# A change to a kernel

A Trainium2 kernel in raw Bass. Each change is traced through the code before it is run; then its result is given, and at the end why.

## The kernel

This version passes the check below. Parts that the changes do not touch are left out, as marked.

~~~python
from contextlib import ExitStack
import numpy as np
import concourse.bass as bass
from concourse import mybir
F32 = mybir.dt.float32
BF16 = mybir.dt.bfloat16
I32 = mybir.dt.int32
U32 = mybir.dt.uint32
ALU = mybir.AluOpType
ACT = mybir.ActivationFunctionType
AX = mybir.AxisListType
RMAX = bass.bass_isa.ReduceOp.max
RADD = bass.bass_isa.ReduceOp.add
P = 128
RB = 112
BPC = 4
CH = RB * BPC
EC = P
CPG = 4
GE = EC * CPG
WIN = 64
GWIN = 256
DCH = 16
TB = 2
TOK = P * TB
SLOTS = 8
# ... lines 27 to 36 left out
def wait(eng, sem, value):
    if not isinstance(value, int) or value > 0:
        eng.wait_ge(sem, value)
def hold(eng):
    eng.nop(nofuse=True)
class Chain:
    def __init__(self, eng, sem):
        self.eng, self.sem, self.base, self.n = eng, sem, 0, 0
    def begin(self, base):
        self.base, self.n = base, 0
    def step(self, instruction):
        self.n += 1
        instruction.then_inc(self.sem, 1)
        self.eng.wait_ge(self.sem, self.base + self.n)
def gnn_moe(nc, N, E, x, src, dst, W1, b1, W2, b2, gamma1, beta1, gamma2, beta2,
            rw1, rb1, rw2, rb2, ew1, eb1, ew2, eb2, ew3, eb3, out):
    D = x.shape[1]
    KH = D // P
    NX = ew1.shape[0]
    NCH, NG, NT, STRIDE = sizes(N, E)
    STRIDES = NG // STRIDE
    NPAD = NCH * CH
    NBLK = NCH * BPC
    NW = -(-NPAD // GWIN)
    WIDTH = max(NPAD, NW * GWIN)
    WMAX = NPAD - WIN
# ... lines 63 to 76 stand in the diff
    DUOS = [(a, b) for a in range(NX) for b in range(a + 1, NX)]
    NDUO = len(DUOS)
# ... lines 79 to 85 stand in the diff
    dinv_dram = nc.dram_tensor("dinv_row", (NPAD,), F32, kind="Internal").ap()
    with ExitStack() as ctx:
        def sb(name, shape, dt=F32):
            return ctx.enter_context(nc.sbuf_tensor(name, shape, dt))
        def sem(name):
            return ctx.enter_context(nc.semaphore(name))
        def sems(name, n):
            return [sem(f"{name}{i}") for i in range(n)]
        acc = sb("acc", [P, KH, WIDTH])
        dinvT = sb("dinvT", [P, WIDTH])
        tables = sb("tables", [P, 2 * max(TG * CPG, KH * 2 * CH)])
        relT = tables[:, 0:TG * CPG]
        srcT = tables[:, TG * CPG:2 * TG * CPG]
        ring = sb("ring", [P, max(SLOTS * D, 2 * BPC * (D + 8) + KH * CH)])
# ... lines 100 to 105 left out
        ident = sb("ident", [P, P])
        iota_bf = sb("iota_bf", [P, GWIN], BF16)
# ... lines 108 to 112 left out
        ln_mean = sb("ln_mean", [RB, NBLK])
# ... lines 114 to 126 left out
        ps = ctx.enter_context(nc.psum_tensor("ps", [P, 8, 512], F32))
        accflat = acc[:, :, :].rearrange("p k n -> p (k n)")
        TE = NT * GE
        dst_i = accflat[:, 0:TE].bitcast(I32).rearrange("p (t e) -> p t e", t=NT)
        src_i = accflat[:, TE:2 * TE].bitcast(I32).rearrange("p (t e) -> p t e", t=NT)
        dst_f = accflat[:, 2 * TE:3 * TE].rearrange("p (t e) -> p t e", t=NT)
        src_f = accflat[:, 3 * TE:4 * TE].rearrange("p (t e) -> p t e", t=NT)
        tmp_f = accflat[:, 4 * TE:5 * TE].rearrange("p (t e) -> p t e", t=NT)
        iota_i = accflat[:, 5 * TE:5 * TE + GWIN].bitcast(I32)
        lent = [5 * TE + GWIN]
        def lend(n_bytes):
            a = accflat[:, lent[0]:lent[0] + n_bytes // 4]
            lent[0] += n_bytes // 4
            assert lent[0] <= KH * WIDTH
            return a
# ... lines 142 to 161 stand in the diff
        lin_tmp = rbuf[:, 0, :, :].rearrange("p b f -> p (b f)")[:, 0:KH * CH].rearrange("p (k n) -> p k n", k=KH)
        y_row = [mem[0:RB, n * BPC * D:(n + 1) * BPC * D].rearrange("p (b f) -> p b f", b=BPC)
                 for mem in (ring, rows_mem) for n in range(2)]
        ybuf = [mem[:, at:at + KH * CH].rearrange("p (k n) -> p k n", k=KH) for mem, at in ((onehot_mem, 0), (rows_mem, 2 * BPC * D))]
        v_row = [buf[0:RB, u, :, :] for buf in (xbuf, rbuf) for u in range(2)]
        LATE_BLOCKS = LATE * BPC
# ... lines 168 to 174 stand in the diff
            def take(self, parts, *shape):
                n = int(np.prod(shape))
                a = self.mem[0:parts, self.at:self.at + n]
                self.at += n
                assert self.at <= self.mem.shape[1]
                if len(shape) == 1:
                    return a
                names = "abcd"[:len(shape)]
                return a.rearrange(f"p ({' '.join(names)}) -> p {' '.join(names)}", **dict(zip(names, shape)))
        ln_bias = ln_tmp[:, 1, :]
        B2 = 2 * BPC
        EA, EB = 2 * KH * D + 2 * KH + 1, KH * D + D
        old_dinv = Region(dinvT)
        x_in = [[xbuf[0:RB, 0, :, :], xbuf[0:RB, 1, :, :]], [old_dinv.take(RB, BPC, D) for _ in range(2)]]
# ... lines 189 to 233 left out
        tile_e_int = old_acc.take(1, 2, TILES).bitcast(I32)
        RANKS = 128
        def w_of(u, x, m, k, n0, n1):
            at = (0, KH * D, EA)[m] + k * D
            return we[u][x][:, at + n0:at + n1]
# ... lines 239 to 242 left out
        span_ready, span_all, flag_ready, w_ready = sem("span_ready"), sem("span_all"), sem("flag_ready"), sem("w_ready")
        edges_ready, dst_turned, dst_kept = sem("edges_ready"), sem("dst_turned"), sem("dst_kept")
        rel_ready, tables_turned, tables_ready, src_kept = sem("rel_ready"), sem("tables_turned"), sem("tables_ready"), sem("src_kept")
        dinv_in = sem("dinv_in")
# ... lines 247 to 252 stand in the diff
        row_chain = sem("row_chain")
        dve_chain = sem("dve_chain")
        got = sems("got", SLOTS)
        stage_ready, chunks_used = sem("stage_ready"), sem("chunks_used")
# ... lines 257 to 260 left out
        x_in_sem = sems("x_in", 4)
        v_ready, v_turned, v_kept = sem("v_ready"), sem("v_turned"), sem("v_kept")
        y_copied = sem("y_copied")
        stored = sems("stored", 4)
# ... lines 265 to 288 left out
        def nodes(ap, t):
            return ap[bass.ds(t * CH, CH), :].rearrange("(b p) f -> p b f", p=RB)
        def in_pairs(eng, body, last=PAIRS):
            for u in range(2):
                body(u, u)
            if last > 1:
                with eng.Fori(1, last) as i:
                    for u in range(2):
                        body(i * 2 + u, u)
        def turned_rows(q):
            return ps[0:RB, 2 * q:2 * q + 2, :].rearrange("p a (b f) -> p (a b) f", b=2)
        def in_fours(eng, body, first=0, last=NCH):
            for t in range(first, 4):
                body(t, t % 4)
            if NCH > 8:
                with eng.Fori(1, NCH // 4 - 1) as i:
                    for q in range(4):
                        body(i * 4 + q, q)
            for t in range(max(NCH - 4, 4), last):
                body(t, t % 4)
        def strides(eng, fours, end, middle=None):
            per = STRIDE // 4
            def stride(g):
                at = 0
                if isinstance(g, int) and g == 0:
                    fours(0)
                    at = 1
                for upto, then in ((per // 2, middle), (per, end)):
                    if upto > at:
                        hold(eng)
                        with eng.Fori(at, upto) as i:
                            fours(g * per + i)
                        at = upto
                    if then:
                        then(g)
            for g in range(3):
                stride(g)
# ... lines 326 to 332 stand in the diff
            return (t - u) // 2 if isinstance(t, int) else t // 2
        def routing(eng, body):
            loops = max((PAIRS - 1) // XBUFS - 1, 0)
            for i in range(-1, XBUFS - 1):
                body(i, i % XBUFS, i + 1 < PAIRS, i + 2 < PAIRS)
            if loops:
                with eng.Fori(1, loops + 1) as j:
                    for k in range(XBUFS):
                        body(j * XBUFS + k - 1, (k - 1) % XBUFS, True, True)
            for i in range(XBUFS - 1 + loops * XBUFS, PAIRS):
                body(i, i % XBUFS, i + 1 < PAIRS, i + 2 < PAIRS)
        def tiles(eng, body):
# ... lines 345 to 354 left out
        def _(sp):
# ... lines 356 to 367 left out
            sp.dma_start(w_all, w_dram.rearrange("(o n) -> o n", o=1).to_broadcast([P, NT * P])).then_inc(w_row, 16)
            def stat_load(t, u):
                wait(sp, stats_done, t - 1)
                sp.dma_start(xbuf[0:RB, u, :, :], nodes(x, t)).then_inc(stat_x_in[u], 16)
            def late_load(n):
                sp.dma_start(x_late[:, bass.ds(n * BPC, BPC), :], nodes(x, EARLY + n)).then_inc(late_in, 16)
# ... lines 374 to 379 left out
            if LATE + 1 < EARLY // 2:
                with sp.Fori(LATE + 1, EARLY // 2) as i:
                    for u in range(2):
                        stat_load(i * 2 + u, u)
            sp.wait_ge(dinv_ready, 1)
            sp.dma_start(dinv_dram.rearrange("(h l) -> h l", l=P), dg[:, :]).then_inc(dn_in, 16)
            sp.wait_ge(dn_in, 16)
            sp.dma_start(dn[:, :], dinv_dram.rearrange("(n p) -> n p", p=RB)).then_inc(dn_in, 16)
            sp.wait_ge(stats_done, EARLY)
            def v_load(t, q):
                wait(sp, v_ready, t - 3)
# ... lines 391 to 405 stand in the diff
            DINV_STEP = 2 * STRIDE * CPG // NCH
            def dinv_load(t):
                wait(sp, chunks_used, t * DINV_STEP)
                sp.dma_start(dinvT[:, bass.ds(t * CH, CH)], dinv_row[:, bass.ds(t * CH, CH)].to_broadcast([P, CH])).then_inc(dinv_in, 16)
            sp.wait_ge(v_turned, NCH)
            dinv_load(0)
            with sp.Fori(1, NCH) as t:
                dinv_load(t)
            def y_store(t, q):
                sp.wait_ge(y_copied, t + 1)
                sp.dma_start(nodes(t_dram[1], t), y_row[q]).then_inc(stored[q], 16)
            in_fours(sp, y_store)
            sp.wait_ge(lin_scaled[1], NCH)
            with nc.allow_non_contiguous_dma(reason="small vectors, one feature a partition"):
                sp.dma_start(rw1_sb, rw1.rearrange("(k p) n -> p k n", p=P)).then_inc(router_in, 16)
                sp.dma_start(rb1_sb, rb1.rearrange("(p o) -> p o", o=1)).then_inc(router_in, 16)
                sp.dma_start(rw2_sb, rw2).then_inc(router_in, 16)
                sp.dma_start(rb2_sb, rb2.rearrange("(o n) -> o n", o=1).to_broadcast([RB, NX])).then_inc(router_in, 16)
            def x_load(t, q):
                wait(sp, x1_done, t - 3)
                sp.dma_start(x_in[q // 2][q % 2], nodes(x, t)).then_inc(x_in_sem[q], 16)
# ... lines 427 to 432 left out
            for e in range(NX):
# ... lines 434 to 436 left out
                sp.dma_start(wx[:, e, EA + KH * D:EA + EB], eb3[e:e + 1, :].to_broadcast([P, D])).then_inc(experts_in, 16)
            with nc.allow_non_contiguous_dma(reason="small vectors, one feature a partition"):
                for b_d, at in ((eb1, 2 * KH * D), (eb2, 2 * KH * D + KH)):
                    for k in range(KH):
                        sp.dma_start(wx[:, :, at + k], b_d[:, k * P:(k + 1) * P].rearrange("e p -> p e")).then_inc(experts_in, 16)
# ... lines 442 to 446 left out
            sp.dma_start(routed[NDUO * XR:NDUO * XR + TOK, :].rearrange(whole, b=TB), fill_flat).then_inc(filled, 16)
            for tail in tails:
                sp.dma_start(routed[bass.ds(tail, TOK), :].rearrange(whole, b=TB), fill_flat).then_inc(filled, 16)
            sp.wait_ge(filled, 16 * (NDUO + 1))
            for q in range(XBUFS):
                sp.wait_ge(routed_out[q], 16 * B2 * len(range(q, PAIRS, XBUFS)))
            def tile_load(s, u):
                wait(sp, y_biased, 3 * s - 5 if not isinstance(s, int) or s >= 2 else 0)
                hold(sp)
                at = sp.value_load(tile_at_int[0:1, bass.ds(s, 1)], min_val=0, max_val=NDUO * XR)
                sp.dma_start(tile_rows[u].rearrange("p b f -> p (b f)"),
                             routed[bass.ds(at, TOK), :].rearrange(whole, b=TB)).then_inc(rows_in[u], 16)
            sp.wait_ge(tiles_known, 2)
            in_pairs(sp, tile_load, TILES // 2)
            for u in range(2):
                sp.wait_ge(added[u], 16 * TB * TILES // 2)
        @block.gpsimd
        def _(pool):
            pool.memset(ident[:, :], 0.0).then_inc(ident_ready, 1)
            pool.iota(iota_i, pattern=[[1, GWIN]], base=0, channel_multiplier=0).then_inc(iota_ready, 1)
            pool.iota(group_i, pattern=[[P, NT]], base=0, channel_multiplier=1).then_inc(group_ready, 1)
            pool.wait_ge(ident_ready, 1)
            pool.affine_select(out=ident[:, :], in_=ident[:, :], compare_op=ALU.not_equal, fill=1.0, base=0,
                               pattern=[[-1, P]], channel_multiplier=1).then_inc(ident_ready, 1)
            pool.memset(zeros_bf, 0.0).then_inc(ident_ready, 1)
# ... lines 472 to 478 stand in the diff
                    pool.wait_ge(stored[q], 16 * (NCH // 4) * (layer + 1))
                def gather(i, u, first):
                    c0 = i * (2 * SLOTS) + u * SLOTS
                    pool.wait_ge(stage_ready, i * 2 + u + 1 + layer * STAGES)
                    for s in range(SLOTS):
                        wait(pool, chunks_used, c0 + s - SLOTS + 1 + done)
                        hold(pool)
                        pool.indirect_dma_start(
                            out=slots[:, s, :], out_offset=None, in_=t_dram[layer],
                            in_offset=bass.IndirectOffsetOnAxis(ap=idx_stage[:, u, s:s + 1], axis=0),
# ... lines 489 to 496 left out
            def keep_y(t, u):
                pool.wait_ge(y_ready, t + 1)
                hold(pool)
                pool.tensor_copy(acc[:, :, bass.ds(t * CH, CH)], ybuf[u]).then_inc(y_kept, 1)
# ... lines 501 to 503 left out
            pool.iota(iota_pb, pattern=[[RB, B2]], base=0, channel_multiplier=1).then_inc(masks_made, 1)
# ... lines 505 to 528 left out
            def put_rows(s, u):
                pool.wait_ge(y_weighted, s + 1)
                wait(pool, added[1 - u], 16 * TB * (half(s - 1, 1 - u) + 1) if not isinstance(s, int) or s > 0 else 0)
                hold(pool)
                for b in range(TB):
# ... lines 534 to 536 left out
                    pool.wait_ge(added[u], 16 * TB * half(s, u) + 16 * b + 16)
# ... lines 538 to 540 left out
        def _(act):
# ... lines 542 to 549 left out
            def row_stats(t, u):
# ... lines 551 to 566 left out
                act.activation(ln_tmp[:, 0, bass.ds(t * BPC, BPC)], ln_part[:, 2, :], ACT.Copy, scale=1.0 / D).then_inc(stats_done, 1)
            in_pairs(act, row_stats, EARLY // 2)
            act.wait_ge(root_wanted, 1)
            act.activation(dg, dg, ACT.Sqrt).then_inc(root_done, 1)
            act.wait_ge(root_wanted, 2)
            act.activation(ln_rstd[:, :], ln_tmp[:, 0, :], ACT.Sqrt).then_inc(root_done, 1)
            def v_keep(t, q):
                act.wait_ge(v_turned, t + 1)
                hold(act)
                act.activation(acc[:, :, bass.ds(t * CH, CH)], ps[:, 2 * q:2 * q + KH, 0:CH], ACT.Copy).then_inc(v_kept, 1)
            in_fours(act, v_keep)
            def aggregate(layer):
# ... lines 579 to 587 left out
                def keep_window(g, u):
                    act.wait_ge(chunks_used, (g + 1) * CPG + done)
                    wait(act, win_turned, g - 1 + layer * NG if not isinstance(g, int) or g > 1 else 0)
# ... lines 591 to 623 left out
            bad = act.value_load(bad_int[0:1, 0:1], min_val=0, max_val=1)
            aggregate(L1)
            act.wait_ge(bn_ready, 1)
            def relu(t):
                for k in range(KH):
                    part = acc[:, k, bass.ds(t * CH, CH)]
                    last = act.activation(part, part, ACT.Relu, bias=bn_sc[:, 3, k:k + 1], scale=bn_sc[:, 2, k:k + 1])
                last.then_inc(relu_done, 1)
            with act.Fori(0, NCH) as t:
                relu(t)
            aggregate(L2)
            act.wait_ge(bn_ready, 2)
# ... lines 636 to 642 stand in the diff
                    at = t * BPC + b
                    last = act.activation(xhat[u][:, b, :], x_in[par][u][:, b, :], ACT.Identity,
                                          bias=ln_bias[:, bass.ds(at, 1)], scale=ln_rstd[:, bass.ds(at, 1)])
                last.then_inc(xhat_done, 1)
            def norm_x1(p, q):
# ... lines 648 to 650 left out
                for b in range(BPC):
                    at = BPC + b
                    last = act.activation(rbuf[0:RB, 1, b, :], xrow[q][:, at, 0:D], ACT.Identity,
                                          bias=shift8[:, at:at + 1], scale=rstd8[:, at:at + 1])
# ... lines 655 to 662 left out
            def keep_xfT(t):
# ... lines 664 to 666 left out
                act.activation(xfT, ps[:, 4:4 + KH, 0:CH], ACT.Copy).then_inc(xfT_done, 1)
            def router_hidden(t):
# ... lines 669 to 671 left out
                act.activation(rhT, ps[:, 6, 0:CH], ACT.Relu, bias=rb1_sb[:, 0:1]).then_inc(rhT_done, 1)
# ... lines 673 to 708 left out
            def take_hidden(s, u, x, e):
# ... lines 710 to 715 left out
                act.activation(we[u][x][:, 0:EA].unsqueeze(1), wx[:, bass.ds(e, 1), 0:EA], ACT.Copy).then_inc(expert_a, 1)
            def take_last(s, u, x, e):
# ... lines 718 to 721 left out
                act.activation(we[u][x][:, EA:EA + EB].unsqueeze(1), wx[:, bass.ds(e, 1), EA:EA + EB], ACT.Copy).then_inc(expert_b, 1)
# ... lines 723 to 727 left out
            def hidden(layer, s, u, x):
# ... lines 729 to 735 left out
                act.activation(hT[x][:, 0, :], ps[:, 1 + 2 * x, 0:TOK], ACT.Relu, bias=bias).then_inc(out_sem, 1)
# ... lines 737 to 760 left out
        def _(dve):
# ... lines 762 to 764 left out
            dve.tensor_copy(iota_bf[:, :], iota_i).then_inc(iota_bf_ready, 1)
# ... lines 766 to 782 left out
            dve.tensor_reduce(flags[:, 0:1], whi[:, :], AX.X, ALU.max).then_inc(span_ready, 1)
# ... lines 784 to 789 left out
            def keep_table(table):
                for n in range(NT):
                    ng = min(P, TG - n * P)
                    turned = ps[:, n, :].rearrange("p (j g) -> p g j", j=CPG)
# ... lines 794 to 796 left out
            for n in range(NT):
                last = dve.tensor_scalar(dst_f[:, n, :], dst_f[:, n, :], wlo[:, n:n + 1], None, ALU.subtract)
            last.then_inc(rel_ready, 1)
            keep_table(dstT_i.rearrange("p (g j) -> p g j", j=CPG)).then_inc(dst_kept, 1)
            dve.wait_ge(dst_kept, 1)
# ... lines 802 to 812 stand in the diff
            first_w = w_all[:, 0:NG].rearrange("p (b g) -> p b g", g=BASE_GROUPS)[:, :, 0]
# ... lines 814 to 820 stand in the diff
                wait(dve, deg_summed, before)
                width = oh.shape[1]
                here = bass.ds(d * DCH, DCH)
                pairs = [P, DCH // 2, LOW, 2]
                dve.tensor_tensor(oh_lo[u], iota_rep[:, 0:LOW, 0:2].unsqueeze(1).to_broadcast(pairs),
                                  loT[:, here].rearrange("p (a j) -> p a j", j=2).unsqueeze(2).to_broadcast(pairs), ALU.is_equal)
# ... lines 827 to 851 stand in the diff
                step(dve.tensor_tensor(m2, st[:, :, 2], st[:, :, 5], ALU.add))
                step(dve.tensor_scalar(mean, sm, 0.5, None, ALU.mult))
# ... lines 854 to 872 stand in the diff
            dve.wait_ge(root_done, 2)
            step(dve.reciprocal(ln_rstd[:, :], ln_rstd[:, :]))
            dve.wait_ge(flag_ready, 1)
            dve.wait_ge(w_row, 48)
            bad = dve.value_load(bad_int[0:1, 0:1], min_val=0, max_val=1)
            def aggregate(run):
                def sums(at, width):
                    return acc[:, :, bass.ds(at, width)]
                def partial(u, width):
                    return ps[:, 2 * u:2 * u + KH, 0:width]
                def make_onehot(g, u):
                    for j in range(CPG):
                        last = dve.tensor_scalar(onehot[:, u, j, 0:WIN], iota_bf[:, 0:WIN],
                                                 relT[:, bass.ds(g * CPG + j, 1)], None, ALU.is_equal)
                    last.then_inc(oh_fast, 1)
                def fast(g, u):
                    dve.wait_ge(chunks_used, (g + 1) * CPG + run * GATHERS)
# ... lines 890 to 892 left out
                    dve.wait_ge(win_turned, g + 1 + run * NG)
                    wait(dve, ev_fast, g + run * NG if not isinstance(g, int) or g > 0 else 0)
                    dve.tensor_tensor(sums(w, WIN), sums(w, WIN), ps[:, 2 + u, 0:KH * WIN].rearrange("p (k w) -> p k w", k=KH),
                                      ALU.add).then_inc(ev_fast, 1)
                def general(g):
                    dve.wait_ge(rk_gen[run], g * (NW + 1) + 1)
                    hold(dve)
                    dve.tensor_copy(relk[:, :], relT[:, bass.ds(g * CPG, CPG)]).then_inc(rk_gen[run], 1)
                    with dve.Fori(0, NW) as k:
# ... lines 902 to 909 left out
                        dve.tensor_scalar(relk[:, :], relk[:, :], float(GWIN), None, ALU.subtract).then_inc(rk_gen[run], 1)
# ... lines 911 to 915 left out
                    dve.memset(marker[:, run, 2:3], 0.0).then_inc(chunks_used, CPG)
                def scale(t, bank=4):
                    dve.wait_ge(dinv_in, 16 * NCH)
# ... lines 919 to 922 left out
                    dve.tensor_tensor(lin_tmp, ps[:, bank:bank + KH, 0:CH], part, ALU.mult).then_inc(lin_scaled[run], 1)
# ... lines 924 to 938 left out
                with dve.If(bad == 0):
# ... lines 940 to 942 left out
                    dve.wait_ge(ev_fast, NG * (run + 1))
# ... lines 944 to 948 left out
                with dve.Else():
# ... lines 950 to 954 left out
                    dve.wait_ge(ev_gen[run], NG * NW + 1)
# ... lines 956 to 960 left out
                step(stats(NCH - 1, TAIL))
# ... lines 962 to 966 left out
                step(dve.reciprocal(bn_sc[:, 1, :], bn_sc[:, 0, :]))
                step(dve.tensor_tensor(bn_sc[:, 2, :], vec[:, 3 * run + 1, :], bn_sc[:, 1, :], ALU.mult))
                step(dve.tensor_tensor(bn_sc[:, 3, :], bn_mv[:, :, 0], bn_sc[:, 2, :], ALU.mult))
                dve.tensor_tensor(bn_sc[:, 3, :], vec[:, 3 * run + 2, :], bn_sc[:, 3, :], ALU.subtract).then_inc(bn_ready, 1)
            dve.wait_ge(dn_turned, 1)
# ... lines 972 to 987 stand in the diff
            def y_cols(t, u):
                dve.wait_ge(relu_done, t + 1)
                wait(dve, y_turned, t - 1)
                wait(dve, y_kept, t - 1)
                dve.tensor_tensor(ybuf[u], acc[:, :, bass.ds(t * CH, CH)],
                                  dinvT[:, bass.ds(t * CH, CH)].unsqueeze(1).to_broadcast([P, KH, CH]), ALU.mult).then_inc(y_ready, 1)
            def y_step(t, q):
                if not isinstance(t, int) or t + 1 < NCH:
                    y_cols(t + 1, (q + 1) % 2)
                dve.wait_ge(y_turned, t + 1)
                dve.wait_ge(stored[q], 16 * (NCH // 4 + t // 4))
# ... lines 999 to 1002 left out
            dve.wait_ge(y_kept, NCH)
# ... lines 1004 to 1012 left out
            dve.tensor_scalar(ln_bias, ln_bias, -1.0, None, ALU.mult).then_inc(ln_bias_ready, 1)
# ... lines 1014 to 1016 left out
            def x1_rows(t, u, par, p, q):
# ... lines 1018 to 1020 left out
                rows = ps[0:RB, 2 * u:2 * u + 2, :].rearrange("p a (b f) -> p (a b) f", b=2)
                hold(dve)
                dve.tensor_tensor(xhat[u], rows, xhat[u], ALU.add).then_inc(z_added, 1)
# ... lines 1024 to 1038 left out
            def xf_rows(p, q):
# ... lines 1040 to 1044 left out
                dve.scalar_tensor_tensor(out=shift8, in0=mean8, scalar=-1.0, in1=rstd8, op0=ALU.mult, op1=ALU.mult).then_inc(rstd_ready, 1)
# ... lines 1046 to 1075 left out
            def route2(i):
# ... lines 1077 to 1086 left out
                dve.tensor_tensor(mb_bf, across(duo_mark), duo.to_broadcast([RB, B2, NDUO]), ALU.is_equal).then_inc(mb_ready, 1)
# ... lines 1088 to 1127 left out
            dve.wait_ge(zb_done, NCH)
# ... lines 1129 to 1159 left out
            def hidden(layer, s, u, x):
# ... lines 1161 to 1167 left out
                dve.tensor_scalar(hT[x][:, 1, :], ps[:, 2 + 2 * x, 0:TOK], bias, 0.0, ALU.add, ALU.max).then_inc(out_sem, 1)
# ... lines 1169 to 1176 left out
            def keep_ids(s, u):
                dve.wait_ge(expert_a, 2 * s + 1)
                wait(dve, added[u], 16 * TB * half(s, u))
                hold(dve)
                number, first, second, best = [tile_rows[u][:, :, D + n] for n in range(4)]
# ... lines 1182 to 1194 left out
            def biases(s, u):
                rows = [yrow[u][:, b, :] for b in range(TB)]
# ... lines 1197 to 1205 left out
            def y_rows(s, u):
                rows = [yrow[u][:, b, :] for b in range(TB)]
# ... lines 1208 to 1227 left out
        def _(pe):
            def turn(out, in_, last_sem=None):
                n = in_.shape[0]
                return pe.transpose(out, in_, ident[0:n, 0:n])
            def turn_table(table, bank):
                for n in range(NT):
                    for j in range(CPG):
                        last = turn(ps[:, bank + n, j * P:(j + 1) * P], table[:, n, j * P:(j + 1) * P])
# ... lines 1236 to 1239 left out
            turn_table(src_f, NT).then_inc(dst_turned, 1)
            pe.wait_ge(rel_ready, 1)
            pe.wait_ge(dst_kept, 1)
            turn_table(dst_f, 0).then_inc(tables_turned, 1)
            pe.wait_ge(src_kept, 1)
# ... lines 1245 to 1289 stand in the diff
            bad = pe.value_load(bad_int[0:1, 0:1], min_val=0, max_val=1)
            def aggregate(run):
                done = run * GATHERS
                def product(j, s):
                    for k in range(KH):
                        last = pe.matmul(ps[:, k, 0:GWIN], slots[:, s, k * P:(k + 1) * P], onehot_gen[:, j, :],
                                         start=j == 0, stop=j == CPG - 1)
# ... lines 1297 to 1299 left out
                def turn_window(g, u):
                    pe.wait_ge(win_kept, g + 1 + run * NG)
                    wait(pe, ev_fast, g - 1 + run * NG if not isinstance(g, int) or g > 1 else 0)
# ... lines 1303 to 1306 left out
                def fast(i, q):
                    g, u = i * 4 + q, q % 2
                    pe.wait_ge(oh_fast, g + 1 + run * (NG + 2))
                    for j in range(CPG):
                        s = (q * CPG + j) % SLOTS
                        landed(s, i * 2 + (q * CPG + j) // SLOTS)
                        pe.matmul(ps[0:WIN, u, 0:D], onehot[:, u, j, 0:WIN], slots[:, s, :],
                                  start=j == 0, stop=j == CPG - 1).then_inc(chunks_used, 1)
# ... lines 1315 to 1345 left out
                def stride_middle(g):
                    if not isinstance(g, int) or g >= 2:
                        pe.wait_ge(ev_fast, g * STRIDE + run * NG)
# ... lines 1349 to 1352 left out
                with pe.If(bad == 0):
                    strides(pe, fours, stride_end, stride_middle)
                    turn_window(NG - 1, (NG - 1) % 2)
                    pe.wait_ge(ev_fast, NG * (run + 1))
                    for t in range(STRIDES - 2, NCH):
                        wait(pe, lin_scaled[run], t if t == STRIDES - 2 else t - 1)
# ... lines 1359 to 1361 left out
                with pe.Else():
                    with pe.Fori(0, NG // 2) as i:
# ... lines 1364 to 1367 left out
                    with pe.Fori(1, NCH) as t:
                        lin(t)
            pe.wait_ge(dn_in, 32)
            turn(ps[0:RB, 7, 0:NBLK], dn[:, :]).then_inc(dn_turned, 1)
            def v_turn(t, q):
                pe.wait_ge(v_ready, t + 1)
# ... lines 1374 to 1382 stand in the diff
            def y_turn(t, q):
                pe.wait_ge(y_ready, t + 1)
                wait(pe, y_copied, t - 3)
                for b in range(BPC):
                    for k in range(KH):
                        at = (b % 2) * D + k * P
                        last = turn(ps[0:RB, 2 * q + b // 2, at:at + P], ybuf[q % 2][:, k, b * RB:(b + 1) * RB])
                last.then_inc(y_turned, 1)
            in_fours(pe, y_turn)
            pe.wait_ge(y_copied, NCH)
# ... lines 1393 to 1395 left out
            def turn_z(t, u):
# ... lines 1397 to 1399 left out
                for b in range(BPC):
                    for k in range(KH):
                        at = (b % 2) * D + k * P
# ... lines 1403 to 1419 left out
            def router_logits(t, u):
# ... lines 1421 to 1423 left out
                for b in range(BPC):
                    at = (u * BPC + b) * 8
# ... lines 1426 to 1461 left out
            pe.wait_ge(run_ready, PAIRS)
# ... lines 1463 to 1472 left out
            def hidden(layer, s, u, x):
                if layer == 0:
                    pe.wait_ge(xT_done, s + 1)
                    pe.wait_ge(expert_a, 2 * s + x + 1)
                    for f in (h2_act, h2_dve):
                        wait(pe, f, 2 * s + x - 1 if not isinstance(s, int) or s > 0 else 0)
# ... lines 1479 to 1517 left out
def kernel(**inputs):
# ... lines 1519 to 1524 left out
    n_chunks, _, n_tables, _ = sizes(n_nodes, n_edges)
    pads = {"x": (n_chunks * CH, 0), "src": (n_tables * P * GE, 0), "dst": (n_tables * P * GE, -1)}
    arrays, args = {}, []
    for name in _INS:
        a = _np.ascontiguousarray(inputs[name])
        if name in pads:
            rows, fill = pads[name]
# ... lines 1532 to 1536 left out
    shape = (n_chunks * CH + P, inputs["x"].shape[1])
# ... lines 1538 to 1541 left out
~~~

## The check

Each version is built for the chip and then run in the instruction-level simulator with its race detector on. The run must end, and the outputs must be finite and agree with the reference within bounds. A version can fail by a data race, a semaphore race, a deadlock, NaN or inf, wrong values, a read of memory that it has not written, or a refusal by the build. The simulator fills memory that was never written with NaN and refuses most reads of bytes that still belong to an earlier tile. The race detector takes semaphore waits and drains, with what follows from them, as order. Queue order serves between TensorE's matmuls and transposes, except in the row-tile case below; on another engine it does not order a compute instruction's write after an earlier compute instruction's read, whatever the distance. It also counts as data races, when nothing orders them, two engines on one PSUM bank and 32-partition quadrant, reads included; two matmuls from different row tiles of one tiling mode into one bank and quadrant; and two Pool instructions in which different Q7 cores both read or both write the same 16 partitions, the cores being counted from each operand's start partition. A wait on an engine's compute instruction covers its earlier compute instructions. Most reads of SBUF or PSUM bytes last written under another tensor's name are refused, padding included.

## Change 1, to the kernel above

~~~diff
--- before.py
+++ after.py
@@ -63,14 +63,15 @@
     TG = min(NT * P, NG + 32)
     TAIL = N - (NCH - 1) * CH
     PAIRS = NCH // 2
-    LOW = P // 2
+    LOW = P // 4
     NHI = NPAD // LOW
+    HALF = NHI // 2
     DSTEPS = NG * CPG // DCH
-    DBASE = 4 if DSTEPS % 4 == 0 else 2
+    DBUF, DBASE = 4, 2
     HWIN = 12
     NBASE = DSTEPS // DBASE
     BASE_GROUPS = NG // NBASE
-    LATE = 2 * min(4, NCH // 6, WIDTH // (2 * BPC * (D + 9)))
+    LATE = 4 * min(2, NCH // 12, WIDTH // (4 * BPC * (D + 9)))
     EARLY = NCH - LATE
     ROW = D + 8
     XR = NPAD + TOK
@@ -79,7 +80,7 @@
     TILES = (NPAD + NDUO * (TOK - 1)) // TOK
     TILES += TILES % 2
     LEVELS = -(-NPAD // TOK)
-    assert D == 256 and 3 <= STRIDES <= NCH + 1 and PAIRS >= 4 and NPAD % P == 0 and NHI <= GWIN and LATE < EARLY // 2 and NHI >= 2 * HWIN and NHI % 2 == 0 and NHI // 2 <= P and 2 * (NHI + HWIN) <= 512 and DSTEPS >= 4 and NBLK <= P and NT <= 4 and 0 < TAIL <= CH and rw1.shape[1] == P and TILES <= GWIN and NX <= 8 and KH * TOK <= 512 and TB * D <= 512
+    assert D == 256 and 3 <= STRIDES <= NCH + 1 and PAIRS >= 4 and NPAD % P == 0 and NHI % 4 == 0 and HALF <= GWIN and DSTEPS % DBUF == 0 and 0 < LATE and NCH % 4 == 0 and WIDTH >= LATE * BPC * (D + 9) + 3 * BPC * D and LATE < EARLY // 2 and HALF >= 2 * HWIN and NHI // 4 <= P and NHI + HWIN <= 512 and DSTEPS >= 4 and NBLK <= P and NT <= 4 and 0 < TAIL <= CH and rw1.shape[1] == P and TILES <= GWIN and NX <= 8 and KH * TOK <= 512 and TB * D <= 512
     t_dram = [nc.dram_tensor(f"messages_{n}", (NPAD, D), F32, kind="Internal").ap() for n in (1, 2)]
     routed = nc.dram_tensor("routed_rows", (NDUO * XR + TOK, ROW), F32, kind="Internal").ap()
     w_dram = nc.dram_tensor("window_starts", (NT * P,), I32, kind="Internal").ap()
@@ -142,20 +143,20 @@
         group_i, group_f, group_lo = lend(4 * NT).bitcast(I32), lend(4 * NT), lend(4 * NT)
         dstT_i, digit_i = lend(4 * TG * CPG).bitcast(I32), lend(4 * TG * CPG).bitcast(I32)
         loT, hiT = lend(2 * TG * CPG).bitcast(BF16), lend(2 * TG * CPG).bitcast(BF16)
-        hrT = lend(2 * TG * CPG).bitcast(BF16)
+        hrT, hfT = lend(2 * TG * CPG).bitcast(BF16), lend(4 * TG * CPG)
+        highT = [hiT, hrT]
         w_all, base_i, base_f = lend(4 * NT * P).bitcast(I32), lend(4 * NBASE).bitcast(I32), lend(4 * NBASE)
         zeros_bf = lend(2 * P).bitcast(BF16)
         deg_check, deg_bad = lend(16), lend(4).bitcast(I32)
-        pair_total, parity = lend(8), lend(8)
-        iota_rep = lend(2 * max(NHI, LOW) * DCH).bitcast(BF16).rearrange("p (w j) -> p w j", j=DCH)
-        oh_lo = [lend(2 * LOW * DCH).bitcast(BF16).rearrange("p (a w j) -> p a w j", j=2, w=LOW) for _ in range(DBASE)]
-        oh_hi = [lend(2 * NHI * DCH).bitcast(BF16).rearrange("p (w j) -> p w j", j=DCH) for _ in range(2)]
-        oh_win = [oh_hi[u % 2][:, u // 2 * HWIN:(u // 2 + 1) * HWIN, :] for u in range(DBASE)]
+        iota_rep = lend(2 * HALF * DCH).bitcast(BF16).rearrange("p (w j) -> p w j", j=DCH)
+        oh_lo = [lend(2 * LOW * DCH).bitcast(BF16).rearrange("p (a w j) -> p a w j", j=2, w=LOW) for _ in range(DBUF)]
+        oh_hi = [lend(2 * HALF * DCH).bitcast(BF16).rearrange("p (w j) -> p w j", j=DCH) for _ in range(2)]
+        oh_win = [oh_hi[u % 2][:, u // 2 * HWIN:(u // 2 + 1) * HWIN, :] for u in range(DBUF)]
         rel3 = relT.rearrange("p (g j) -> p g j", j=CPG)
         src3 = srcT.bitcast(I32).rearrange("p (g j) -> p g j", j=CPG)
         srcidx = srcT.bitcast(I32)
-        dg = ring[0:NHI // 2, 0:P]
-        counted_in = ring[:, P:P + 2 * NHI].rearrange("p (j h) -> p j h", j=2)
+        dg = ring[0:NHI // 4, 0:P]
+        counted_in = ring[0:LOW, P:P + NHI]
         slots = ring[:, 0:SLOTS * D].rearrange("p (s f) -> p s f", s=SLOTS)
         onehot = onehot_mem[:, 0:2 * CPG * WIN].rearrange("p (u j w) -> p u j w", u=2, j=CPG)
         onehot_gen = onehot_mem[:, :].rearrange("p (j w) -> p j w", j=CPG)
@@ -168,7 +169,18 @@
         x_late = dinvT[0:RB, 0:LATE_BLOCKS * D].rearrange("p (b f) -> p b f", f=D)
         st_late = dinvT[0:RB, LATE_BLOCKS * D:LATE_BLOCKS * (D + 6)].rearrange("p (b s) -> p b s", s=6)
         sum_late, dif_late, m2_late = [dinvT[0:RB, LATE_BLOCKS * (D + n):LATE_BLOCKS * (D + n + 1)] for n in (6, 7, 8)]
-        v_out = [dinvT[0:RB, q * BPC * D:(q + 1) * BPC * D].rearrange("p (b f) -> p b f", b=BPC) for q in range(4)]
+        v_early = [mem[0:RB, at:at + BPC * D].rearrange("p (b f) -> p b f", b=BPC)
+                   for mem, at in [(dinvT, LATE_BLOCKS * (D + 9) + n * BPC * D) for n in range(3)] + [(ring, 0)]]
+        def v_rows_of(t, q):
+            return v_early[q] if not isinstance(t, int) or t < EARLY else x_late[:, (t - EARLY) * BPC:(t - EARLY + 1) * BPC, :]
+        def in_rows(eng, body):
+            for t in range(4):
+                body(t, t)
+            with eng.Fori(1, EARLY // 4) as i:
+                for q in range(4):
+                    body(i * 4 + q, q)
+            for t in range(EARLY, NCH):
+                body(t, t % 4)
         class Region:
             def __init__(self, mem, start=0):
                 self.mem, self.at = mem, start
@@ -247,6 +259,7 @@
         deg_onehot, deg_summed, dinv_ready = sem("deg_onehot"), sem("deg_summed"), sem("dinv_ready")
         base_ready, deg_total, deg_checked, deg_flag, deg_kept, dg_turned = [
             sem(n) for n in ("base_ready", "deg_total", "deg_checked", "deg_flag", "deg_kept", "dg_turned")]
+        high_ready = sem("high_ready")
         dn_turned, root_wanted, root_done = sem("dn_turned"), sem("root_wanted"), sem("root_done")
         stat_x_in, stats_done = sems("stat_x_in", 2), sem("stats_done")
         late_in = sem("late_in")
@@ -326,7 +339,7 @@
             if STRIDES > 3:
                 with eng.Fori(3, STRIDES) as g:
                     stride(g)
-        deg_sums = ps[:, NT, 0:2 * (NHI + HWIN)].rearrange("p (j h) -> p j h", j=2)
+        deg_sums = ps[0:LOW, NT, 0:NHI + HWIN]
         def last_banks(t):
             return 4 if t < STRIDES - 1 or (t - STRIDES) % 2 == 0 else 6
         def half(t, u):
@@ -391,15 +404,15 @@
                 sp.dma_start(v_row[q], nodes(x, t)).then_inc(x_in_sem[q], 16)
             def v_store(t, q):
                 sp.wait_ge(v_ready, t + 1)
-                sp.dma_start(nodes(t_dram[0], t), v_out[q]).then_inc(stored[q], 16)
+                sp.dma_start(nodes(t_dram[0], t), v_rows_of(t, q)).then_inc(stored[q], 16)
             for q in range(4):
                 v_load(q, q)
-            with sp.Fori(1, NCH // 4) as i:
+            with sp.Fori(1, EARLY // 4) as i:
                 for q in range(4):
                     v_store(i * 4 + q - 4, q)
                     v_load(i * 4 + q, q)
-            for q in range(4):
-                v_store(NCH - 4 + q, q)
+            for t in range(EARLY - 4, NCH):
+                v_store(t, t % 4)
             for q in range(4):
                 sp.wait_ge(stored[q], 16 * (NCH // 4))
             dinv_row = dinv_dram.rearrange("(o n) -> o n", o=1)
@@ -472,7 +485,7 @@
             pool.wait_ge(span_ready, 1)
             pool.partition_all_reduce(flags[:, 1:2], flags[:, 0:1], P, RMAX).then_inc(span_all, 1)
             pool.wait_ge(deg_total, 1)
-            pool.partition_all_reduce(deg_check[:, 1:2], deg_check[:, 0:1], P, RADD).then_inc(deg_checked, 1)
+            pool.partition_all_reduce(deg_check[0:LOW, 1:2], deg_check[0:LOW, 0:1], LOW, RADD).then_inc(deg_checked, 1)
             def gathers(layer):
                 done = layer * GATHERS
                 for q in range(4):
@@ -636,7 +649,7 @@
             act.wait_ge(router_in, 16 * NROUTER)
             act.wait_ge(ln_bias_ready, 1)
             def norm_x(t, u, par):
-                act.wait_ge(x_in_sem[par * 2 + u], 16 * (NCH // 4 + t // 4 + 1))
+                act.wait_ge(x_in_sem[par * 2 + u], 16 * (EARLY // 4 + t // 4 + 1))
                 wait(act, x1_done, t - 1)
                 hold(act)
                 for b in range(BPC):
@@ -802,11 +815,10 @@
             step(dve.tensor_scalar(digit_i, dstT_i, LOW - 1, None, ALU.bitwise_and))
             step(dve.tensor_copy(loT, digit_i))
             step(dve.tensor_scalar(digit_i, dstT_i, LOW.bit_length() - 1, None, ALU.arith_shift_right))
-            dve.tensor_copy(hiT, digit_i)
+            step(dve.tensor_copy(hfT, digit_i))
             dve.wait_ge(iota_bf_ready, 1)
             dve.wait_ge(ident_ready, 2)
-            dve.tensor_reduce(parity, ident[:, :].rearrange("p (l j) -> p j l", j=2), AX.X, ALU.add)
-            step(dve.tensor_copy(iota_rep, iota_bf[:, 0:max(NHI, LOW)].unsqueeze(2).to_broadcast([P, max(NHI, LOW), DCH])))
+            step(dve.tensor_copy(iota_rep, iota_bf[:, 0:HALF].unsqueeze(2).to_broadcast([P, HALF, DCH])))
             dve.wait_ge(tables_turned, 1)
             keep_table(rel3).then_inc(tables_ready, 1)
             dve.wait_ge(w_row, 48)
@@ -814,7 +826,7 @@
             step(dve.tensor_scalar(base_i, first_w, LOW.bit_length() - 1, None, ALU.arith_shift_right))
             step(dve.tensor_copy(base_f, base_i))
             by_base = "p (b c) -> p b c"
-            dve.tensor_tensor(hrT[:, 0:NG * CPG].rearrange(by_base, b=NBASE), hiT[:, 0:NG * CPG].rearrange(by_base, b=NBASE),
+            dve.tensor_tensor(hrT[:, 0:NG * CPG].rearrange(by_base, b=NBASE), hfT[:, 0:NG * CPG].rearrange(by_base, b=NBASE),
                               base_f.unsqueeze(2).to_broadcast([P, NBASE, DBASE * DCH]), ALU.subtract).then_inc(base_ready, 1)
             dve.wait_ge(base_ready, 1)
             def deg_step(d, u, high, oh, before):
@@ -827,25 +839,27 @@
                 dve.tensor_tensor(oh, iota_rep[:, 0:width, :],
                                   high[:, here].unsqueeze(1).to_broadcast([P, width, DCH]), ALU.is_equal).then_inc(deg_onehot, 1)
             def fast_steps(b):
-                for u in range(DBASE):
-                    d = b * DBASE + u
-                    deg_step(d, u, hrT, oh_win[u], d - DBASE + 1)
+                for u in range(DBUF):
+                    d = b * DBUF + u
+                    deg_step(d, u, hrT, oh_win[u], d - DBUF + 1)
             fast_steps(0)
-            if NBASE > 1:
-                with dve.Fori(1, NBASE) as b:
-                    fast_steps(b)
+            with dve.Fori(1, DSTEPS // DBUF) as b:
+                fast_steps(b)
             dve.wait_ge(deg_summed, DSTEPS + 1)
-            step(dve.tensor_reduce(pair_total, deg_sums, AX.X, ALU.add))
-            step(dve.tensor_tensor(pair_total, pair_total, parity, ALU.mult))
-            dve.tensor_reduce(deg_check[:, 0:1], pair_total, AX.X, ALU.add).then_inc(deg_total, 1)
+            dve.tensor_reduce(deg_check[0:LOW, 0:1], deg_sums, AX.X, ALU.add).then_inc(deg_total, 1)
             dve.wait_ge(deg_checked, 1)
-            step(dve.tensor_scalar(deg_check[:, 2:3], deg_check[:, 1:2], float(E), None, ALU.not_equal))
-            dve.tensor_copy(deg_bad, deg_check[:, 2:3]).then_inc(deg_flag, 1)
+            step(dve.tensor_scalar(deg_check[0:LOW, 2:3], deg_check[0:LOW, 1:2], float(E), None, ALU.not_equal))
+            dve.tensor_copy(deg_bad[0:LOW, :], deg_check[0:LOW, 2:3]).then_inc(deg_flag, 1)
             dve.wait_ge(deg_flag, 1)
             uncounted = dve.value_load(deg_bad[0:1, 0:1], min_val=0, max_val=1)
             with dve.If(uncounted == 1):
-                in_pairs(dve, lambda d, u: deg_step(d, u, hiT, oh_hi[u], d + DSTEPS), DSTEPS // 2)
-                dve.wait_ge(deg_summed, 2 * DSTEPS + 1)
+                dve.tensor_copy(hiT, hfT)
+                dve.tensor_scalar(hrT, hfT, -float(HALF), None, ALU.add).then_inc(high_ready, 1)
+                dve.wait_ge(high_ready, 1)
+                for h in range(2):
+                    seen = (1 + h) * DSTEPS
+                    in_pairs(dve, lambda d, u, h=h, seen=seen: deg_step(d, u, highT[h], oh_hi[u], d + seen), DSTEPS // 2)
+                dve.wait_ge(deg_summed, 3 * DSTEPS + 1)
             def mean_var(st, sm, df, m2, mean, var, step):
                 step(dve.tensor_tensor(sm, st[:, :, 1], st[:, :, 4], ALU.add))
                 step(dve.tensor_tensor(df, st[:, :, 1], st[:, :, 4], ALU.subtract))
@@ -854,19 +868,19 @@
                 step(dve.tensor_tensor(df, df, df, ALU.mult))
                 step(dve.scalar_tensor_tensor(out=m2, in0=df, scalar=D / 4.0, in1=m2, op0=ALU.mult, op1=ALU.add))
                 return dve.tensor_scalar(var, m2, 1.0 / D, EPS, ALU.mult, ALU.add)
-            dve.tensor_copy(counted_in, deg_sums[:, :, 0:NHI]).then_inc(deg_kept, 1)
+            dve.tensor_copy(counted_in, deg_sums[:, 0:NHI]).then_inc(deg_kept, 1)
             dve.wait_ge(late_in, 16 * LATE)
             for b in range(LATE_BLOCKS // 2):
                 dve.bn_stats(st_late[:, b, :], x_late[:, b, :])
             dve.wait_ge(dg_turned, 1)
-            dve.tensor_scalar(dg, ps[0:NHI // 2, NT + 1, 0:P], 1.0, None, ALU.add).then_inc(root_wanted, 1)
-            dve.wait_ge(root_done, 1)
-            dve.reciprocal(dg, dg).then_inc(dinv_ready, 1)
+            dve.tensor_scalar(dg, ps[0:NHI // 4, NT + 1, 0:P], 1.0, None, ALU.add).then_inc(root_wanted, 1)
             for b in range(LATE_BLOCKS // 2, LATE_BLOCKS):
                 last = dve.bn_stats(st_late[:, b, :], x_late[:, b, :])
             step(last)
             step(mean_var(st_late, sum_late, dif_late, m2_late, ln_mean[:, NBLK - LATE_BLOCKS:NBLK],
                           ln_tmp[:, 0, NBLK - LATE_BLOCKS:NBLK], step))
+            dve.wait_ge(root_done, 1)
+            dve.reciprocal(dg, dg).then_inc(dinv_ready, 1)
             dve.wait_ge(stats_done, EARLY)
             early = ln_tmp[:, 0, 0:NBLK - LATE_BLOCKS]
             dve.tensor_scalar(early, early, EPS, None, ALU.add).then_inc(root_wanted, 1)
@@ -972,16 +986,21 @@
             step(dve.tensor_copy(dcol[:, :], ps[0:RB, 7, 0:NBLK]))
             step(dve.tensor_tensor(dcol[:, :], dcol[:, :], ln_rstd[:, :], ALU.mult))
             def v_rows(t, q):
-                dve.wait_ge(x_in_sem[q], 16 * (t // 4 + 1))
-                wait(dve, stored[q], 16 * (t // 4))
-                wait(dve, v_turned, t - 3)
-                hold(dve)
+                rows = v_rows_of(t, q)
+                if not isinstance(t, int) or t < EARLY:
+                    dve.wait_ge(x_in_sem[q], 16 * (t // 4 + 1))
+                    wait(dve, stored[q], 16 * (t // 4))
+                    wait(dve, v_turned, t - 3)
+                    hold(dve)
+                    x_rows = v_row[q]
+                else:
+                    x_rows = rows
                 for b in range(BPC):
                     at = t * BPC + b
-                    last = dve.tensor_scalar(v_out[q][:, b, :], v_row[q][:, b, :], ln_mean[:, bass.ds(at, 1)],
+                    last = dve.tensor_scalar(rows[:, b, :], x_rows[:, b, :], ln_mean[:, bass.ds(at, 1)],
                                              dcol[:, bass.ds(at, 1)], ALU.subtract, ALU.mult)
                 last.then_inc(v_ready, 1)
-            in_fours(dve, v_rows)
+            in_rows(dve, v_rows)
             dve.wait_ge(consts_in, 16 * NCONST)
             dve.wait_ge(v_kept, NCH)
             aggregate(L1)
@@ -1245,45 +1264,44 @@
             pe.wait_ge(ident_ready, 3)
             pe.wait_ge(base_ready, 1)
             def deg_zeros(start):
-                return pe.matmul(ps[:, NT, 0:2 * (NHI + HWIN)], zeros_bf, zeros_bf[:, 0:1].to_broadcast([P, 2 * (NHI + HWIN)]),
+                return pe.matmul(deg_sums, zeros_bf[:, 0:LOW], zeros_bf[:, 0:1].to_broadcast([P, NHI + HWIN]),
                                  start=start, stop=not start)
-            def pair_product(u, j, oh, at, start, stop):
-                return pe.matmul(deg_sums[:, :, at], oh_lo[u][:, j, :, :].rearrange("p w j -> p (w j)"),
-                                 oh[:, :, 2 * j:2 * j + 2].rearrange("p w j -> p j w"), start=start, stop=stop)
+            def column_product(u, j, oh, at, start, stop):
+                return pe.matmul(deg_sums[:, at], oh_lo[u][:, j // 2, :, j % 2], oh[:, :, j], start=start, stop=stop)
             deg_zeros(True)
-            with pe.Fori(0, NBASE) as b:
-                base = pe.value_load(base_i[0:1, bass.ds(b, 1)], min_val=0, max_val=NHI - 1)
-                for k in range(DBASE):
-                    pe.wait_ge(deg_onehot, b * DBASE + k + 1)
-                    hold(pe)
-                    for j in range(DCH // 2):
-                        last = pair_product(k, j, oh_win[k], bass.ds(base, HWIN), False, False)
-                    last.then_inc(deg_summed, 1)
+            with pe.Fori(0, DSTEPS // DBUF) as b:
+                for n in range(DBUF // DBASE):
+                    base = pe.value_load(base_i[0:1, bass.ds(b * (DBUF // DBASE) + n, 1)], min_val=0, max_val=NHI - 1)
+                    for k in range(n * DBASE, (n + 1) * DBASE):
+                        pe.wait_ge(deg_onehot, b * DBUF + k + 1)
+                        hold(pe)
+                        for j in range(DCH):
+                            last = column_product(k, j, oh_win[k], bass.ds(base, HWIN), False, False)
+                        last.then_inc(deg_summed, 1)
                 hold(pe)
             deg_zeros(False).then_inc(deg_summed, 1)
             pe.wait_ge(deg_flag, 1)
             uncounted = pe.value_load(deg_bad[0:1, 0:1], min_val=0, max_val=1)
-            def deg_product(d, u, first=False, final=False):
-                pe.wait_ge(deg_onehot, DSTEPS + d + 1)
+            def deg_product(h, d, u, first=False, final=False):
+                pe.wait_ge(deg_onehot, (1 + h) * DSTEPS + d + 1)
                 hold(pe)
-                for j in range(DCH // 2):
-                    last = pair_product(u, j, oh_hi[u], slice(0, NHI), first and j == 0, final and j == DCH // 2 - 1)
+                for j in range(DCH):
+                    last = column_product(u, j, oh_hi[u], slice(h * HALF, (h + 1) * HALF), first and j == 0, final and j == DCH - 1)
                 last.then_inc(deg_summed, 1)
             with pe.If(uncounted == 1):
-                for u in range(2):
-                    deg_product(u, u, first=u == 0, final=False)
-                if DSTEPS > 4:
-                    with pe.Fori(1, DSTEPS // 2 - 1) as i:
-                        for u in range(2):
-                            deg_product(i * 2 + u, u)
-                for u in range(2):
-                    deg_product(DSTEPS - 2 + u, u, final=u == 1)
+                for h in range(2):
+                    for u in range(2):
+                        deg_product(h, u, u, first=u == 0, final=False)
+                    if DSTEPS > 4:
+                        with pe.Fori(1, DSTEPS // 2 - 1) as i:
+                            for u in range(2):
+                                deg_product(h, i * 2 + u, u)
+                    for u in range(2):
+                        deg_product(h, DSTEPS - 2 + u, u, final=u == 1)
             pe.wait_ge(deg_kept, 1)
-            for c in range(2):
-                for j in range(2):
-                    last = pe.matmul(ps[0:NHI // 2, NT + 1, c * LOW:(c + 1) * LOW],
-                                     counted_in[:, j, :].rearrange("p (h c) -> p c h", c=2)[:, c, :],
-                                     ident[:, :].rearrange("p (l j) -> p j l", j=2)[:, j, :], start=j == 0, stop=j == 1)
+            for c in range(4):
+                last = pe.matmul(ps[0:NHI // 4, NT + 1, c * LOW:(c + 1) * LOW], counted_in.rearrange("p (h c) -> p c h", c=4)[:, c, :],
+                                 ident[0:LOW, 0:LOW], start=True, stop=True)
             last.then_inc(dg_turned, 1)
             pe.wait_ge(flag_ready, 1)
             pe.wait_ge(tables_ready, 1)
@@ -1374,9 +1392,9 @@
                 wait(pe, v_kept, t - 3)
                 for b in range(BPC):
                     for k in range(KH):
-                        last = turn(ps[:, 2 * q + k, b * RB:(b + 1) * RB], v_out[q][:, b, k * P:(k + 1) * P])
+                        last = turn(ps[:, 2 * q + k, b * RB:(b + 1) * RB], v_rows_of(t, q)[:, b, k * P:(k + 1) * P])
                 last.then_inc(v_turned, 1)
-            in_fours(pe, v_turn)
+            in_rows(pe, v_turn)
             pe.wait_ge(consts_in, 16 * NCONST)
             pe.wait_ge(v_kept, NCH)
             aggregate(L1)
~~~

### Trace

1. Hunks in order.
- Sizes: `LOW` 64→32, `NHI = NPAD // 32`, new `HALF`, `DBUF, DBASE = 4, 2`, `LATE` a multiple of 4, new asserts.
- Lent memory: adds `hfT` (f32) and `highT`, drops `pair_total, parity`. `iota_rep` and `oh_hi` are `HALF` wide, `oh_lo` is halved. `dg` and `counted_in` are reshaped.
- `v_out` becomes `v_early` (three in `dinvT`, one in `ring`), plus `x_late` in place. New `in_rows`; new semaphore `high_ready`.
- `deg_sums` is `[0:32, NT, 0:NHI+12]`.
- SP: v loads only for `EARLY` chunks. Pool: all-reduce over 32 partitions. ACT: count base `EARLY // 4`.
- DVE: digits, fast steps, check, two-pass fallback, moved `root_done` wait, `v_rows`.
- PE: column products, fallback, four turning matmuls, `v_turn`.

2. Sizes. `sizes` and N are left out. The old assert `LATE < EARLY // 2` excludes NCH = 24 (8 < 8), so NCH = 20 or 28 serve as trials. NCH = 28: NPAD 12544, NHI 392, HALF 196, NHI//4 = 98, NHI+12 = 404 ≤ 512, LATE 8, EARLY 20, and 8·4·265 + 3072 = 11552 ≤ 12544. NCH = 20: NHI 280, LATE 4, EARLY 16, and 7312 ≤ 8960. Both satisfy those asserts. `DSTEPS % DBUF == 0` rests on an unseen E. The old line chose `DBASE` by this same divisibility, so neither outcome is shown.

3. Lent space. `hfT` adds 16·TG bytes, 6144 at TG = 384. `oh_lo` falls from 8192 to 4096 bytes if `DBASE` was 4, and `iota_rep` and `oh_hi` keep their size because HALF equals the old NHI. At TG = 384 and with that `DBASE`, growth is about 2 KiB, and the total cannot be formed without NT.

4. Exactness. Can high digits up to 391 survive bf16? `hfT` is f32 and `hrT = hfT - base_f` is rounded only after subtracting; 0..11 are exact and distant values cannot round into that range. Padding -1 gives high digit -1, which matches nothing. In the fallback `hiT` is compared with 0..195; 257 rounds to 256, outside the range. `hrT = hfT - HALF` is exact where it can match. `iota_bf[:, 0:HALF]` has 256 columns available.

5. Shapes. `hfT[:, 0:NG*CPG]` with b = NBASE = NG/8 gives c = 32 = `DBASE * DCH`. `first_w` has g = 8, hence NBASE entries. PE reads index `b*2 + n`, n = 0, 1, for 4 steps per trip: b = 0 reads bases 0, 1; b = 1 reads 2, 3; the last reads NBASE-2, NBASE-1. A base is at most NHI-1, so the window ends by NHI+11, inside `deg_sums`.

6. Products. `oh_lo[u][:, j // 2, :, j % 2]` is [128, 32] and `oh[:, :, j]` is [128, 12], giving out [32, 12]. K is 128 and matches. The Trainium skill's PSUM page says a `first_mm` clears the bits of the whole bank on the quadrants written. `deg_zeros(True)` does that and sets the bits of every column 0..403, so later products add. Every column that DVE reduces is written.

7. Fast-phase semaphores. DVE step d waits `deg_summed >= d - 3`, so step 4 waits 1 and step 7 waits 4. PE waits `b*4 + k + 1`. Buffers u = 0..3 are reused only after product d-4. The closing zeros give DSTEPS+1, as waited.

8. Fallback counts. h = 0, d = 0 waits DSTEPS. d = 2 waits DSTEPS+2, which is zeros plus product 0. h = 1, d = 0 waits 2·DSTEPS, so product DSTEPS-2 of pass 0 is finished. The end is 3·DSTEPS+1. PE waits `(1 + h) * DSTEPS + d + 1`, which matches. Does h = 1's `start` lose h = 0's columns? Only bits are cleared; the data stay, and nothing writes those columns again. Overwriting `hrT` after its fast reads is ordered: `deg_summed` at DSTEPS+1 follows PE's waits on every `deg_onehot`. `high_ready` covers both new writes.

9. Check value. The sum over 32 partitions reaches `deg_check[0:LOW, 1:2]`, and `deg_bad[0:LOW, :]` covers partition 0, which both value loads read. Each edge counts at most once, so a sum equal to E means completeness.

10. Turning. `counted_in` [32, NHI] seen as (h c) with c = 4 gives K = 32, M = 98. dg[h, 32c + l] counts node (4h+c)·32 + l = 128h + 32c + l, the order of `"(h l) -> h l", l=P`. Each matmul has its own columns and needs no sum with another. All four use row tile 0.

11. Moved wait. ACT's square root on `dg` needs only `root_wanted` 1, issued before the late statistics. DVE waits `root_done` before `reciprocal`. The late `ln_tmp` columns are stepped before `root_wanted` reaches 2. SP issues the late loads before it waits `dinv_ready`, as far as printed, so no cycle appears.

12. v path on SP. NCH = 28: loads 0..3; trips i = 1..4 store 0..15 and load 4..19; then stores 16..27. Each `stored[q]` gets 7·16 = `16 * (NCH // 4)`. Each `x_in_sem[q]` gets 5·16, and `norm_x` at t = 0 waits 16·(5+1). These agree, since EARLY is a multiple of 4.

13. v buffers. Early t = 4 waits `stored[0] >= 16` and `v_turned >= 1`, which frees buffer 0. Late t reads and writes `x_late` with identical patterns. DVE has waited `late_in`, and its `bn_stats` reads ended at `step(last)`. The block index (t-EARLY)·4 agrees with `late_load`. `v_early` in `dinvT` starts past the `D + 9` area. `dinv_load` follows all `stored` and `v_turned >= NCH`, so its overwrite is ordered.

14. `ring` at t = 3 overlaps `dg` and `counted_in`. SP's read of `dg` ended at `dn_in` 16; PE waits 32, then `dn_turned`, on which DVE waits. PE's read of `counted_in` ended at `dg_turned`. Both are closed.

15. Can gathers overwrite `ring` slots 0-3 while PE still turns chunk EARLY-1? Pool waits `stored`, but late `v_rows` have no `v_turned` wait, so `stored` alone proves only turns through EARLY-5. Another order must come from `stage_ready`. Its producer is left out. If it sits in `aggregate` on ACT, it follows `v_keep`, which waits `v_turned` NCH; on DVE it follows `dve.wait_ge(v_kept, NCH)`. Either covers the reads. No printed line shows an earlier producer, so this stays the weakest point.

16. PSUM. `v_turn` keeps its `v_kept` t-3 guard on banks 2q, 2q+1, and ACT's `in_fours` visits the same (t, t % 4). DVE's read of bank NT+1 precedes `v_ready`. The dn turn uses bank 7, and NT+1 ≤ 5.

17. Weighing. Counts, layouts and precision all close. The riskiest new access is `v_early[3]` in `ring` against the first gathers, closed by `act.wait_ge(v_turned, t + 1)` or `dve.wait_ge(v_kept, NCH)` ahead of `aggregate`, provided staging lies there. The unseen divisibility assert is a lesser risk. A pass is forecast.

Verdict before the run: it passes the check (chance of passing: 80 in 100).

### Result

The version passed the check. It also gave the right result on a Trainium2 chip.

## Why change 1 passed

A near version deadlocked:

~~~text
DeadlockException: Deadlock detected!
simulate(): machine quiescent with 48 timeline(s) still parked — deadlock:
  core 0 I-12170: parked on SemWait { wait: SyncWait { sync_type: semaphore, id: 104, ant_name: Some("dn_in"), wait_mode: sem_ge_imm, wait_value: Some(32), wait_reg: None }, receive_overhead_ns: 29 }
  core 0 I-12190: 
~~~

From that version to this one:

~~~diff
--- before.py
+++ after.py
@@ -260,4 +260,5 @@
         base_ready, deg_total, deg_checked, deg_flag, deg_kept, dg_turned = [
             sem(n) for n in ("base_ready", "deg_total", "deg_checked", "deg_flag", "deg_kept", "dg_turned")]
+        high_ready = sem("high_ready")
         dn_turned, root_wanted, root_done = sem("dn_turned"), sem("root_wanted"), sem("root_done")
         stat_x_in, stats_done = sems("stat_x_in", 2), sem("stats_done")
@@ -853,6 +854,7 @@
             uncounted = dve.value_load(deg_bad[0:1, 0:1], min_val=0, max_val=1)
             with dve.If(uncounted == 1):
-                step(dve.tensor_scalar(hiT, hfT, 1.0, None, ALU.mult))
-                step(dve.tensor_scalar(hrT, hfT, -float(HALF), None, ALU.add))
+                dve.tensor_copy(hiT, hfT)
+                dve.tensor_scalar(hrT, hfT, -float(HALF), None, ALU.add).then_inc(high_ready, 1)
+                dve.wait_ge(high_ready, 1)
                 for h in range(2):
                     seen = (1 + h) * DSTEPS
~~~

The riskiest spot is the fallback block `with dve.If(uncounted == 1):`. `Chain.step` runs `self.n += 1` while the kernel is being built, then emits a wait on `self.base + self.n`. The increment exists at run time only if its instruction runs. The binding of `step` on DVE is left out; `Chain` and `dve_chain` are printed.

The near version put two `step(...)` calls inside the If. When the block is skipped, the count at build time is two ahead of the semaphore. The next chained wait after it, likely the one of `step(last)` for the late statistics, can never be met. DVE then never reaches `dve.reciprocal(dg, dg).then_inc(dinv_ready, 1)`. SP stays at `sp.wait_ge(dinv_ready, 1)` and sends neither DMA on `dn_in`. The message shows a wait parked on `dn_in` at 32, which matches `pe.wait_ge(dn_in, 32)`. DVE's own parked line is not printed, so its position is likely.

This version ends the two writes with `.then_inc(high_ready, 1)` and waits for `high_ready` in the same branch. Increment and wait are both skipped or both run, and the chain is untouched. The wait also orders the reads of `hiT` and `hrT` after both writes. The kernel before the change had no `step` in that block. The rule comes from the code.

The trace in hindsight. The forecast was right. Step 8 handled the deciding line only as data order: `high_ready` "covers both new writes". It never asked why `step` was not used there, nor compared the chain's count on the skipped path; step 17 named the `ring` reuse as riskiest instead.

Step 11 is false: `root_wanted` 1 is not "issued before the late statistics". The first `LATE_BLOCKS // 2` calls of `bn_stats` precede it, 16 of 32 at NCH = 28. Its finding of no cycle stands.

Step 15 rested on the left-out producer of `stage_ready`, and steps 2 and 3 on unprinted sizes. The pass settles, for these inputs, the asserts, the space and the checker's view of the gathers. Which way the If went is not printed; the skipped path is likely, so the fallback's results are probably not run.

To carry over. When instructions are added inside a run-time If, check whether a helper counts semaphore increments at build time: a skipped increment leaves every later wait of that chain too high, and one cure is to give such a block its own semaphore waited on inside it.
